# A change to a kernel

A Trainium2 kernel in Tile. Each change is traced through the code before it is run; then its result is given, and at the end why.

## The inputs

From the reference program:

~~~python
kernel_name = 'mk_perceiver_d1_seqx_r2_412ca3'
~~~

The reference program's inputs, by name, type and shape:

~~~text
x: float32 [16, 64, 512]
ctx_1024: float32 [16, 512, 512]
mask_BxS2_bf1: bool [16, 512]
L0_xattn_g_x: float32 [512]
L0_xattn_b_x: float32 [512]
L0_xattn_g_l: float32 [512]
L0_xattn_b_l: float32 [512]
L0_xattn_w_q: float32 [512, 512]
L0_xattn_w_kv: float32 [512, 1024]
L0_xattn_w_out: float32 [512, 512]
L0_xattn_g_o: float32 [512]
L0_xattn_b_o: float32 [512]
L0_attn_Wq: float32 [512, 512]
L0_attn_Wk: float32 [512, 512]
L0_attn_Wv: float32 [512, 512]
L0_attn_Wo: float32 [512, 512]
L0_attn_lambda_q1: float32 [32]
L0_attn_lambda_k1: float32 [32]
L0_attn_lambda_q2: float32 [32]
L0_attn_lambda_k2: float32 [32]
L0_attn_ln_w: float32 [64]
L0_attn_ln_b: float32 [64]
L0_ffn_w_gate: float32 [1408, 512]
L0_ffn_w_up: float32 [1408, 512]
L0_ffn_w_down: float32 [512, 1408]
~~~

## The kernel

This version passes the check below. Parts that the changes do not touch are left out, as marked.

~~~python
import math
from contextlib import ExitStack
import concourse.bass as bass
import concourse.tile as tile
from concourse import mybir
from concourse.masks import make_identity
from concourse._compat import with_exitstack
F32 = mybir.dt.float32
F32R = mybir.dt.float32r
U32 = mybir.dt.uint32
U8 = mybir.dt.uint8
AF = mybir.ActivationFunctionType
# ... lines 13 to 18 left out
KC = D // P
B = 16
S = 64
N = 512
NJ = N // P
NT = B * S // P
# ... lines 25 to 37 left out
class Common:
    def __init__(self, ctx, tc):
# ... lines 40 to 53 left out
        self.x_mv = const.tile([P, NT, 3], F32, tag="x_mv", name="x_mv")
        self.x = [const.tile([P, D], F32, tag=f"x{t}", name=f"x{t}") for t in range(NT)]
        self.small = ctx.enter_context(tc.tile_pool(name="small", bufs=4))
        self.slots = ctx.enter_context(tc.tile_pool(name="slots", bufs=1))
        self.ps_mm = ctx.enter_context(tc.tile_pool(name="ps_mm", bufs=3, space=PSUM))
# ... lines 59 to 71 left out
    def slot(self, n, name, dt=F32R, shape=(P, KC, D)):
        return self.slots.tile(list(shape), dt, tag=f"s{n}", name=name)
    def mm(self, name):
        return self.ps_mm.tile([P, D], F32, tag="mm", name=name)
    def tr(self, name):
        return self.ps_mm.tile([P, D], F32, tag="mm", name=name)
# ... lines 78 to 93 left out
    def split(self, hi, lo, src, by=None):
        self.nc.scalar.copy(hi, src)
        (by or self.nc.vector).tensor_tensor(lo, src, f32(hi), ALU.subtract)
    def rstd(self, var, n, eps, scale, name):
        nc = self.nc
        r = self.small.tile([P, n], F32, tag=f"rstd{n}", name=f"rstd_{name}")
        nc.gpsimd.tensor_scalar(r, var, scale, eps, ALU.mult, ALU.add)
# ... lines 101 to 120 left out
    def shifted(self, dst, src, mv):
        self.nc.scalar.activation(dst, src, AF.Identity, bias=mv[:, 2:3], scale=mv[:, 1:2])
# ... lines 123 to 130 left out
    def fp4_steps(self, pool, w, n, name, first=None, second=None, tag="q_e"):
# ... lines 132 to 151 left out
        nc.scalar.activation(e, e, AF.Relu, bias=self.mmagic, scale=MAGIC)
# ... lines 153 to 160 left out
class Scratch:
    def __init__(self, ctx, tc):
# ... lines 163 to 165 left out
        self.q = [dram(f"q_d{g}", [P, KC, GT * P]) for g in range(NT // GT)]
        self.k = [dram(f"k_d{g}", [P, KC, GT * P]) for g in range(NT // GT)]
        self.v = [dram(f"v_d{p}", [P, D]) for p in range(NT)]
# ... lines 169 to 180 left out
        for c, (at, n) in enumerate(CHUNKS):
            for w, name in (("g", "w_gate"), ("u", "w_up")):
                self.jobs += [(w, c, k, i[name][k * P : (k + 1) * P, at : at + n]) for k in range(KC)]
        for c, (at, n) in enumerate(CHUNKS):
# ... lines 185 to 196 left out
    def finish(self, all=False):
# ... lines 198 to 216 left out
class Context:
# ... lines 218 to 264 left out
    def low(self, b, c):
        if b < B:
            hi, lo = (t[:, c, :] for t in self.done[b])
            by = (self.cm.nc.vector, self.cm.nc.gpsimd)[c % 2]
            by.tensor_tensor(lo, self.raw[:, c, :], f32(hi), ALU.subtract)
class CrossWeights:
# ... lines 271 to 284 left out
    def turn(self):
        cm, nc = self.cm, self.cm.nc
        n = len(self.NAMES) * KC
        pt = cm.tr("vec_t")[:, :n]
        nc.tensor.transpose(pt, self.rows, cm.ident[:n, :n])
        nc.scalar.copy(self.vec, pt)
# ... lines 291 to 341 left out
def _latents(ctx, tc, cm, sc, i, cw, cx, sa):
    nc = tc.nc
    pool = ctx.enter_context(tc.tile_pool(name="l_1", bufs=1, reuse_waits="tile"))
    groups = [range(g * GT, (g + 1) * GT) for g in range(NT // GT)]
# ... lines 346 to 363 left out
    def low(name, w, k, by=None):
        by = by or (nc.vector, nc.gpsimd)[k % 2]
        by.tensor_tensor(w[1][:, k, :], raws[name, k], f32(w[0][:, k, :]), ALU.subtract)
    def split(name, w, *ks):
        for k in ks:
            high(name, w, k)
            low(name, w, k)
# ... lines 371 to 379 left out
        by = nc.vector if p < GT else nc.gpsimd
# ... lines 381 to 385 left out
    def turn(p):
        g, n = divmod(p, GT)
        if n == 0:
            lns[g] = tuple(
                pool.tile([P, KC, GT * P], F32R, tag=f"ln{h}", bufs=2, name=f"ln{h}_{g}") for h in "hl"
            )
        pt = cm.tr(f"lt_{p}")
        cm.transpose_chunks(pt, zs.pop(p), KC)
        rows[p] = pool.tile([P, KC, P], F32, tag="ln", bufs=2, name=f"ln_{p}")
        for k in range(KC):
            weigh(nc.scalar, rows[p][:, k, :], pt[:, k * P : (k + 1) * P], k)
    def weigh(engine, out, src, k):
        by, plus = cw.gl[:, k : k + 1], cw.bl[:, k : k + 1]
        if engine is nc.scalar:
            engine.activation(out, src, AF.Identity, bias=plus, scale=by)
        else:
            engine.tensor_scalar(out, src, by, plus, ALU.mult, ALU.add)
    class Piece:
# ... lines 404 to 410 left out
        def turn(self, p):
            for k in range(2):
                c = 2 * self.n + k
                nc.tensor.transpose(
                    self.ps[:, k, p * P : (p + 1) * P], zs[p][:, c * P : (c + 1) * P], cm.ident
                )
# ... lines 417 to 454 left out
    def scale(name, *ks):
        for k in ks:
            nc.scalar.mul(raws[name, k], raws[name, k], cw.gx[:, k : k + 1])
# ... lines 458 to 481 left out
    def heads(g, what, w, dst, scale, bias=None):
        hi, lo = chunks(g)
        st = pool.tile([P, KC, GT * P], F32, tag=f"{what}st", name=f"{what}st_{g}")
        def take(m, ps):
            if bias is None:
                nc.scalar.copy(st[:, m, :], ps)
            else:
                nc.scalar.activation(
                    st[:, m, :], ps, AF.Identity, bias=bias[:, m : m + 1], scale=scale
# ... lines 491 to 555 left out
    cw.turn()
# ... lines 557 to 562 left out
    for p in range(GT):
        for piece in pieces:
            piece.turn(p)
    busy(2)
    low("k", w_k, 0, nc.vector)
# ... lines 568 to 572 left out
    low("k", w_k, 1, nc.vector)
# ... lines 574 to 581 left out
    for k in (2, 3):
        low("k", w_k, k, nc.vector)
    for k in range(KC):
        high("q", w_q, k)
    for k in range(KC):
        low("q", w_q, k, nc.vector)
# ... lines 588 to 597 left out
    for k in range(KC):
        during(3 + k, high, "v", w_v, k)
        during((4, 4, 7, 7)[k], low, "v", w_v, k)
        during(7 + k, bias, "v", k)
    during(12, bias_sum, "v", cw.bv, 1.0)
    for n in range(2, NT):
        at = 10 * (n // 2 - 1) + (4 if n < 4 else 0)
# ... lines 605 to 611 left out
    for j in range(NJ):
        during(14 + j, cx.stats, 0, j)
        during(15 + j, scale, "k", j)
# ... lines 615 to 617 left out
        during(24 + j, low, "k", cw.w_k, j)
        during(25 + j, scale, "v", j)
        during(31 + j, centre, "v", j)
        during(32 + j, high, "v", cw.w_v, j)
        during(33 + j, low, "v", cw.w_v, j)
        during(34 + j, cx.high, 0, j)
        during(35 + j, cx.low, 0, j)
# ... lines 625 to 634 left out
    for g, _ in enumerate(groups):
        heads(g, "k", w_k, sc.k, 1.0)
        heads(g, "q", w_q, sc.q, S**-0.5, cw.bq)
        if g + 1 < len(groups):
            for p in groups[g + 1]:
                turn(p)
# ... lines 641 to 644 left out
def cross_attention(tc, cm, sc, i, cw, cx, w1, w2, att, quant):
# ... lines 646 to 687 left out
    def mask(b):
        if b < B:
            nc.scalar.activation(
                masks[b % 2][:, S : S + N], state[b]["mu"], AF.Identity, bias=cm.masked, scale=MASKED
# ... lines 692 to 741 left out
    def softmax(b, a):
# ... lines 743 to 746 left out
        for r, ps in enumerate(st.pop(("sim", a))):
# ... lines 748 to 754 left out
            nc.scalar.activation(
                pr, pr, AF.Exp, bias=least, scale=-1.0, accum_out=st["tot"][:, t : t + 1]
            )
    def turn(b, a, r):
        st = state[b]
        pt = cm.tr(f"prt_{b}_{a}_{r}")
        cm.transpose_chunks(pt, st["pr", a][:, r, columns_of(r)[1]], NJ)
        turned(b, a, r, pt)
# ... lines 763 to 820 left out
        oh = w1.tile([P, KC, P], F32R, tag="oh", name=f"oh_{p}")
# ... lines 822 to 831 left out
    def out_product(p):
        oh, ol = state.pop(("oT", p))
        po = cm.mm(f"po_{p}")
        cm.product(
            po, lambda k: (oh[:, k, :], ol[:, k, :], w_o[0][:, k, :], w_o[1][:, k, :]), range(KC)
        )
        state["po", p] = po, cm.moments(po, f"o_{p}")
    def out_norm(p):
        po, mv = state.pop(("po", p))
        z = w2.tile([P, D], F32, tag="one", name=f"oz_{p}")
        cm.normalize(z, po, f"o_{p}", mv)
        state["oz", p] = z
    def out_add(p):
        z = state.pop(("oz", p))
        nc.gpsimd.tensor_tensor(z, z, rows_o["g_o"], ALU.mult)
        nc.gpsimd.tensor_tensor(z, z, rows_o["b_o"], ALU.add)
        nc.gpsimd.tensor_tensor(cm.x[p], cm.x[p], z, ALU.add)
    def out_moments(p):
        cm.shift(cm.x[p], f"a_{p}", cm.x_mv[:, p, :])
# ... lines 851 to 869 left out
    for b in range(B):
# ... lines 871 to 880 left out
        if b >= 4 and b % 2 == 0:
            out_moments((b - 4) // 2)
# ... lines 883 to 885 left out
        cx.low(b + 1, 0)
# ... lines 887 to 900 left out
        cx.low(b + 1, 1)
# ... lines 902 to 915 left out
        cx.low(b + 1, 2)
        cx.high(b + 1, 3)
        tick()
        values(b, 0)
        cx.every(b + 1)
        cx.low(b + 1, 3)
        cx.stats(b + 2, 0)
        tick()
        if last:
            att.split("Wq", 3)
            att.load("Wv")
        values(b, 1)
        begin(b + 1)
        latents_values(b + 1)
        cx.fetch(b + 2, 2)
        cx.stats(b + 2, 1)
        tick()
        if last:
            att.norm(0)
            att.split("Wk", 0, 1)
        turn(b, 0, 0)
        turn(b, 0, 1)
        scores(b, 1)
        softmax(b, 1)
        around(b + 2, 0, 1)
        if done is not None:
            out_product(done)
        tick()
        values(b, 2)
        cx.fetch(b + 2, 3)
        cx.stats(b + 2, 2)
        tick()
        if done is not None:
            out_norm(done)
            out_add(done)
        if b == 0:
            weight_o(0)
            weight_o(1)
        if b == 2:
            att.sa.load()
        if b == 5:
            att.sa.work()
        if last:
            att.split("Wk", 2, 3)
            att.load("Wo")
            att.turn(0)
        values(b, 3)
        cx.stats(b + 2, 3)
        cx.spread(b + 2)
        mask(b + 1)
        if b == 0:
            weight_o(2)
            weight_o(3)
        quant.tick()
        cx.load(b + 3)
    turn_both(B - 1)
    turn_latents(B - 1)
    att.product(0, "Wq")
    att.split("Wv", 0, 1)
    att.split("Wv", 2, 3)
    finish(B - 1)
    att.rope(0, "Wq")
    att.norm(1)
    att.product(0, "Wk")
    att.rope(0, "Wk")
    out_turn(NT - 1)
    att.product(0, "Wv")
    out_moments(NT - 2)
    att.end(0)
    att.high("Wo", *range(KC))
    att.product(1, "Wq")
    att.cosines(1, "Wq")
    att.sum(0)
    att.mix(0)
    att.product(1, "Wk")
    att.sines(1, "Wq")
    att.add(1, "Wq")
    att.product(1, "Wv")
    att.values(1)
    att.cosines(1, "Wk")
    att.sines(1, "Wk")
    att.add(1, "Wk", nc.vector)
    att.norm(2)
    out_product(NT - 1)
    att.low("Wo", 0, 1)
    out_norm(NT - 1)
    att.low("Wo", 2, 3)
    att.end(1)
    assert not quant.active and not quant.jobs
    return {2: lambda: out_add(NT - 1), 3: lambda: out_moments(NT - 1)}
def by_half(t):
    return t.rearrange("p (c h) d -> p h c d", h=2)
class SelfAttention:
    RAW = {"Wq": 10, "Wk": 11, "Wv": 10, "Wo": 11}
    HOME = {"Wq": 6, "Wk": 0, "Wv": 8, "Wo": 2}
    def __init__(self, cm, i, sa, w1, w2):
        self.cm, self.nc, self.i, self.sa, self.w1, self.w2 = cm, cm.nc, i, sa, w1, w2
        self.W, self.st = {}, {}
    def load(self, name):
        raw = self.st[name, "raw"] = self.cm.slot(self.RAW[name], f"{name}r", F32)
        self.nc.sync.dma_start(raw, self.i[name].rearrange("(k p) n -> p k n", p=P))
    def split(self, name, *ks):
        for k in ks:
            self.high(name, k)
            self.low(name, k)
    def high(self, name, *ks):
        if ks[0] == 0:
            at = self.HOME[name]
            self.W[name] = self.cm.slot(at, f"{name}h"), self.cm.slot(at + 1, f"{name}l")
        for k in ks:
            self.nc.scalar.copy(self.W[name][0][:, k, :], self.st[name, "raw"][:, k, :])
    def low(self, name, *ks):
        hi, lo = self.W[name]
        for k in ks:
            (self.nc.vector, self.nc.gpsimd)[k % 2].tensor_tensor(
                lo[:, k, :], self.st[name, "raw"][:, k, :], f32(hi[:, k, :]), ALU.subtract
            )
    def norm(self, t):
        cm = self.cm
        z = self.w2.tile([P, D], F32, tag="tri", bufs=3, name=f"z_{t}")
        cm.shifted(z, cm.x[t], cm.x_mv[:, t, :])
        self.st["z", t] = z
    def turn(self, t):
        cm, w2 = self.cm, self.w2
        pt = cm.ps_av.tile([P, D], F32, tag="av", name="zt_1") if t == 1 else cm.tr(f"zt_{t}")
        cm.transpose_chunks(pt, self.st.pop(("z", t)), KC)
        zh = w2.tile([P, KC, P], F32R, tag="two_h", bufs=2, name=f"zh_{t}")
        zl = w2.tile([P, KC, P], F32R, tag="two_l", bufs=2, name=f"zl_{t}")
        cm.split(zh, zl, pt.rearrange("p (k n) -> p k n", n=P))
        self.st["zT", t] = zh, zl
    def product(self, t, name):
        zh, zl = self.st["zT", t]
        ps = self.cm.two(f"{name}_{t}")[:, 0, :] if name == "Wk" else self.cm.mm(f"{name}_{t}")
        wh, wl = self.W[name]
        self.cm.product(
            ps, lambda k: (zh[:, k, :], zl[:, k, :], wh[:, k, :], wl[:, k, :]), range(KC)
        )
        self.st["ps", t, name] = ps
    def values(self, t):
        v = self.st["v", t] = self.w1.tile([P, 2, KC, S], F32, tag="v", bufs=4, name=f"v_{t}")
        ps = self.st.pop(("ps", t, "Wv")).rearrange("p (c h d) -> p c h d", h=2, d=S)
        for e in range(2):
            for h in range(2):
                self.nc.scalar.copy(v[h * S : (h + 1) * S, e], ps[e * S : (e + 1) * S, :, h, :])
    def rope(self, t, name):
        self.cosines(t, name)
        self.sines(t, name)
        self.add(t, name)
    def cosines(self, t, name):
        sa = self.sa
        c = self.w1.tile([P, D], F32, tag="prT", bufs=4, name=f"rc_{name[1]}_{t}")
        by_head = (t.rearrange("p (g n) -> p g n", n=HEAD_DIM) for t in (c, self.st["ps", t, name]))
        cos = sa.cos.unsqueeze(1).to_broadcast([P, D // HEAD_DIM, HEAD_DIM])
        self.nc.vector.tensor_tensor(next(by_head), next(by_head), cos, ALU.mult)
        self.st[name[1], t] = c
    def sines(self, t, name):
        nc, G = self.nc, D // HEAD_DIM
        s = self.w1.tile([P, D], F32, tag="o", bufs=2, name=f"rs_{name[1]}_{t}")
        sin = self.sa.sin.rearrange("p (n two) -> p n two", two=2)
        turned, pairs = (
            t.rearrange("p (g n two) -> p g n two", g=G, two=2) for t in (s, self.st.pop(("ps", t, name)))
        )
        for n in range(2):
            nc.vector.tensor_tensor(
                turned[:, :, :, n],
                pairs[:, :, :, 1 - n],
                sin[:, :, n].unsqueeze(1).to_broadcast([P, G, HEAD_DIM // 2]),
                ALU.mult,
            )
        self.st["sines", t, name] = s
    def add(self, t, name, by=None):
        c = self.st[name[1], t]
        (by or self.nc.gpsimd).tensor_tensor(c, c, self.st.pop(("sines", t, name)), ALU.add)
# ... lines 1089 to 1129 left out
    def exp(self, t):
        ex = self.st["ex", t]
        self.nc.scalar.activation(ex, ex, AF.Exp, scale=HEAD_DIM**-0.25)
    def sum(self, t):
        nc = self.nc
        sm = self.st["sm", t] = self.cm.small.tile([P, 16], F32, tag="sm", name=f"sm_{t}")
        nc.vector.tensor_reduce(sm, self.st["ex", t], AX.X, ALU.add)
        nc.vector.reciprocal(sm, sm)
        second = sm.rearrange("p (h two c) -> p h two c", h=2, two=2)[:, :, 1, :]
        nc.vector.tensor_scalar_mul(second, second, self.sa.neglam)
    def mix(self, t):
        nc = self.nc
        ex, sm = self.st.pop(("ex", t)), self.st.pop(("sm", t))
        nc.vector.tensor_tensor(ex, ex, sm.unsqueeze(2).to_broadcast([P, 16, S]), ALU.mult)
        w = self.st["w", t] = self.w1.tile([P, 8, S], F32, tag="k1", name=f"w_{t}")
        both = ex.rearrange("p (h two c) t -> p h two c t", h=2, two=2)
        (nc.vector if t == NT - 1 else nc.gpsimd).tensor_tensor(
            w.rearrange("p (c h) t -> p h c t", h=2), both[:, :, 0], both[:, :, 1], ALU.add
        )
    def turn_w(self, t):
        cm, nc = self.cm, self.nc
        w = self.st.pop(("w", t))
        pt = cm.tr(f"wt_{t}") if t else cm.ps_av.tile([P, D], F32, tag="av", name="wt_0")
        cm.transpose_chunks(pt, w.rearrange("p h t -> p (h t)"), KC)
        wT = self.st["wT", t] = self.w2.tile([P, KC, P], F32, tag="four0", name=f"wT_{t}")
        nc.scalar.copy(wT, pt.rearrange("p (c n) -> p c n", n=P))
    def weigh(self, t):
        v, wT = self.st.pop(("v", t)), self.st.pop(("wT", t))
        even = self.cm.ps_av.tile([P, D], F32, tag="av", name=f"o_{t}_0")
        po = self.st["po", t] = [
            ps[:, : KC * S].rearrange("p (c d) -> p c d", d=S)
            for ps in (even, self.cm.tr(f"o_{t}_1"))
        ]
        for c in range(KC):
            for h in range(2):
                rows = slice(h * S, (h + 1) * S)
                for e in range(2):
                    cols = slice(e * S, (e + 1) * S)
                    self.nc.tensor.matmul(
                        po[h][cols, c, :],
                        lhsT=wT[rows, c, cols],
                        rhs=v[rows, e, c, :],
                        start=True,
                        stop=True,
                    )
    def squares(self, t):
        o = self.st["o", t] = self.w1.tile([P, 8, S], F32, tag="oh", name=f"on_{t}")
        for h, po in enumerate(self.st["po", t]):
            self.nc.scalar.activation(by_half(o)[:, h], po, AF.Square)
    def rms(self, t):
        cm = self.cm
        ms = cm.small.tile([P, 8], F32, tag="ms", name=f"ms_{t}")
        self.nc.vector.tensor_reduce(ms, self.st["o", t], AX.X, ALU.add)
        self.st["r", t] = cm.rstd(ms, 8, RMS_EPS, 1.0 / S, f"o_{t}")
    def scale(self, t):
        r = self.st.pop(("r", t)).unsqueeze(2).to_broadcast([P, 8, S])
        for h, po in enumerate(self.st.pop(("po", t))):
            self.nc.vector.tensor_tensor(
                by_half(self.st["o", t])[:, h], po, by_half(r)[:, h], ALU.mult
            )
    def turn_o(self, t):
        cm, nc, sa = self.cm, self.nc, self.sa
        o = self.st.pop(("o", t))
        pt = cm.tr(f"ot_{t}")
        cm.transpose_chunks(pt, o.rearrange("p h d -> p (h d)"), KC)
        oT = self.w2.tile([P, KC, P], F32, tag="ol", name=f"oT_{t}")
        nc.scalar.activation(
            oT,
            pt.rearrange("p (k n) -> p k n", n=P),
            AF.Identity,
            bias=sa.lnwb[:, 1:2],
            scale=sa.lnwb[:, 0:1],
        )
        oh, ol = (
            self.w1.tile([P, KC, P], F32R, tag="pr", bufs=2, name=f"o{h}_{t}") for h in "hl"
        )
        nc.scalar.copy(oh, oT)
        self.st["oT", t] = oh, ol, oT
    def low_o(self, t):
        oh, ol, oT = self.st["oT", t]
        self.nc.vector.tensor_tensor(ol, oT, f32(oh), ALU.subtract)
    def out(self, t):
        cm = self.cm
        oh, ol, _ = self.st.pop(("oT", t))
        ps = cm.two(f"wo_{t}")[:, 0, :] if t < NT - 3 else cm.mm(f"wo_{t}")
        wh, wl = self.W["Wo"]
        cm.product(
            ps, lambda k: (oh[:, k, :], ol[:, k, :], wh[:, k, :], wl[:, k, :]), range(KC)
        )
        self.nc.vector.tensor_tensor(cm.x[t], ps, cm.x[t], ALU.add)
    def end(self, n):
        self.turn_qk(n)
        if n:
            self.turn_w(n - 1)
        if n + 1 < NT:
            self.turn(n + 1)
        if n > 1:
            self.turn_o(n - 2)
        self.scores(n)
        if n:
            self.weigh(n - 1)
            self.squares(n - 1)
        else:
            self.values(0)
        self.softmax(n, range(1))
        if n:
            self.rms(n - 1)
        self.softmax(n, range(1, 2))
        self.exp(n)
        if n > 1:
            self.low_o(n - 2)
    def rest(self, ff, last):
        first, second = (ff.norm_steps(t) for t in range(2))
        norms = iter(first[:2] + second[:1] + first[2:4] + second[1:2] + first[4:] + second[2:])
        parts = {3: (0, 1, 1), 4: (0, 3, 1), 5: (1, 2, 0), 6: (0, 2, 0), 7: (1, 2, 0)}
        def steps(n, part):
            for _ in range(parts[n][part] if n in parts else 0):
                next(norms)()
        for n in range(2, NT):
            self.product(n, "Wq")
            self.cosines(n, "Wq")
            self.scale(n - 2)
            self.sum(n - 1)
            self.product(n, "Wk")
            if n == NT - 1:
                ff.weights(("g", 1))
            self.mix(n - 1)
            self.sines(n, "Wq")
            self.add(n, "Wq")
            self.product(n, "Wv")
            if n == NT - 1:
                ff.weights(("u", 1), ("d", 0))
            self.values(n)
            if n + 1 < NT:
                self.norm(n + 1)
            self.cosines(n, "Wk")
            self.sines(n, "Wk")
            steps(n, 0)
            self.add(n, "Wk", self.nc.vector)
            if n == NT - 1:
                ff.turn(0)
            if n > 2:
                self.out(n - 3)
            last.get(n, lambda: None)()
            if n == 2:
                ff.weights(("g", 0), ("u", 0))
            steps(n, 1)
            self.end(n)
            steps(n, 2)
        assert not list(norms)
        self.scale(NT - 2)
        self.sum(NT - 1)
        self.out(NT - 3)
        ff.gate((0, 0))
        self.mix(NT - 1)
        ff.up((0, 0))
        ff.gated((0, 0))
        self.turn_o(NT - 2)
        self.low_o(NT - 2)
        ff.turn(1)
        ff.gate((0, 1))
        self.turn_w(NT - 1)
        ff.quantise((0, 0))
        ff.weights(("d", 1))
        ff.gate((1, 0))
        self.weigh(NT - 1)
        self.squares(NT - 1)
        self.rms(NT - 1)
        self.out(NT - 2)
        ff.weights(("g", 2))
        ff.up((0, 1))
        self.scale(NT - 1)
        ff.hidden((0, 1))
        ff.up((1, 0))
        self.turn_o(NT - 1)
        self.low_o(NT - 1)
        ff.hidden((1, 0))
        ff.turn_h((0, 0))
        self.out(NT - 1)
        ff.weights(("u", 2), ("d", 2))
        self.cm.in_order()
class FeedForward:
    def __init__(self, tc, cm, sc, w1, w2, out):
        self.tc, self.cm, self.nc, self.sc, self.out = tc, cm, tc.nc, sc, out
        self.w1, self.w2 = w1, w2
        self.W, self.st = {}, {}
        self.steps = [(t, c) for t in range(2) for c in range(2)] + [(t, 2) for t in range(2)]
        self.steps += [(t, c) for t in range(2, NT) for c in range(len(CHUNKS))]
    def weights(self, *names):
        at = {
            ("g", 0): (4, 5),
            ("u", 0): (10, 11),
            ("d", 0): (6, 7),
            ("g", 1): (0, 1),
            ("u", 1): (8, 9),
            ("d", 1): (4 * ["prT"], ["o", "o", "q_hl"]),
            ("g", 2): (["four1", "four2"], 4 * ["v"]),
            ("u", 2): (2, 3),
            ("d", 2): (["pr", "oh"], ["pr", "q_e"]),
        }
        bufs = {"prT": 4, "v": 4, "o": 2, "pr": 2}
        for w, c in names:
            src = self.sc.dn[c] if w == "d" else self.sc.gu[w, c]
            _, _, nk, n = src.shape
            for h, home in enumerate(at[w, c]):
                chunks = self.W[w, c, h] = []
                if isinstance(home, int):
                    pieces = [(self.cm.slot(home, f"{w}T{c}{h}", F32R, (P, nk, n)), nk)]
                else:
                    pieces = []
                    for x, tag in enumerate(home):
                        many = 2 if tag in ("four1", "four2", "q_hl", "pr") else 1
                        t = self.w1.tile(
                            [P, many, n], F32R, tag=tag, bufs=bufs.get(tag, 1), name=f"{w}T{c}{h}_{x}"
                        )
                        pieces.append((t, many))
                for t, many in pieces:
                    k = len(chunks)
                    self.nc.sync.dma_start(f32(t), src[:, h, k : k + many])
                    chunks += [t[:, x, :] for x in range(many)]
    def norm(self, t):
        for step in self.norm_steps(t):
# ... lines 1352 to 1362 left out
    def turn(self, t):
        cm, w2 = self.cm, self.w2
        pt = cm.ps_av.tile([P, D], F32, tag="av", name=f"xt_{t}") if t < 2 else cm.tr(f"xt_{t}")
        cm.transpose_chunks(pt, self.st.pop(("z", t)), KC)
        both = w2.tile([P, 2, KC, P], F32R, tag=f"fx{t % 2}", name=f"fx_{t}")
        cm.split(both[:, 0], both[:, 1], pt.rearrange("p (k n) -> p k n", n=P))
        self.st["x", t] = both[:, 0], both[:, 1]
# ... lines 1370 to 1464 left out
    def step(self, n):
# ... lines 1466 to 1470 left out
        if s:
            self.up(s)
            self.hidden(s)
            if s[1] == 2 and 2 <= s[0] < NT - 2:
# ... lines 1475 to 1479 left out
        if s and (s == (1, 2) or (s[1] == 1 and 2 <= s[0] < NT - 1)):
            self.turn(s[0] + 1)
# ... lines 1482 to 1494 left out
    w1 = ctx.enter_context(tc.tile_pool(name="work_1", bufs=1, reuse_waits="tile"))
    ff = FeedForward(tc, cm, sc, w1, w2, out)
    att = SelfAttention(cm, i, sa, w1, w2)
# ... lines 1498 to 1500 left out
_INS = {
# ... lines 1502 to 1516 left out
    "Wo": "L0_attn_Wo",
# ... lines 1518 to 1539 left out
def kernel(**inputs):
# ... lines 1541 to 1548 left out
    for name in ("Wq", "Wk", "Wv", "Wo"):
# ... lines 1550 to 1567 left out
~~~

## The check

Each version is built for the chip and then run in the instruction-level simulator with its race detector on. The run must end, and the outputs must be finite and agree with the reference within bounds. A version can fail by a data race, a semaphore race, a deadlock, NaN or inf, wrong values, a read of memory that it has not written, or a refusal by the build. The simulator fills memory that was never written with NaN and refuses most reads of bytes that still belong to an earlier tile. Tile gives a tile its slot at its first write; tiles of one tag take their slots in the order in which the code first writes them, while other ready work may be reordered; a deadlock over slots is found when the kernel is built.

## Change 1, to the kernel above

~~~diff
--- before.py
+++ after.py
@@ -996,13 +996,14 @@
     att.sines(1, "Wk")
     att.add(1, "Wk", nc.vector)
     att.norm(2)
-    out_product(NT - 1)
-    att.low("Wo", 0, 1)
-    out_norm(NT - 1)
-    att.low("Wo", 2, 3)
+    att.low("Wo", *range(KC))
     att.end(1)
     assert not quant.active and not quant.jobs
-    return {2: lambda: out_add(NT - 1), 3: lambda: out_moments(NT - 1)}
+    def out_last():
+        out_product(NT - 1)
+        out_norm(NT - 1)
+        out_add(NT - 1)
+    return {2: out_last, 3: lambda: out_moments(NT - 1)}
 def by_half(t):
     return t.rearrange("p (c h) d -> p h c d", h=2)
 class SelfAttention:
~~~

### Trace

1. Hunks, in order.
   - Removed in the tail of `cross_attention`: `out_product(NT - 1)`, `out_norm(NT - 1)`, and the split between `low("Wo", 0, 1)` and `low("Wo", 2, 3)`.
   - Added: `att.low("Wo", *range(KC))`, which touches slots 2, 3 and 11.
   - Added: `out_last`, returned under key 2. It touches `state["oT", 7]` (tags `oh` and that of `ol`), `w_o`, PSUM tag `mm`, tag `one` and `cm.x[7]`.

2. `low("Wo", *range(4))`. The old calls covered k = 0, 1 and 2, 3; the new one covers 0 to 3. The engine is still vector for even k and gpsimd for odd k. All operands are SBUF tiles, so gpsimd can reach them. `att.high("Wo", *range(KC))` ran earlier and defined `self.W["Wo"]`. The values are unchanged.

3. Does that call now take slot 3 too early? `high` writes only the slot 2 tile, so the first write of slot 3 is in `low`. It used to follow `out_product(7)` and now precedes it. The home of `w_o` is in left-out lines, so whether it is slot 3 is undecided. Slots 4 and 5 are rewritten by `ff.weights(("g", 0), ("u", 0))`, which at n = 2 comes after `last.get(n, ...)()`. A home there would be safe.

4. When does `out_last` run? `rest` walks n = 2..7 and `last.get(n, lambda: None)()` fires key 2 at n = 2. Before it the code issues `att.end(1)`, then for n = 2 the products Wq, Wk and Wv, `scale(0)`, `sum(1)`, `mix(1)`, `values(2)`, `norm(3)` and both rope parts. The closure holds `state`, so the names resolve. `out_add(7)` stays before `out_moments(7)` at n = 3, and `norm(7)` comes at n = 6. The data flow into `cm.x[7]` is sound.

5. Who reuses the inputs of `out_product(7)` meanwhile? Its hi operand is `oh = w1.tile([P, KC, P], F32R, tag="oh", name=f"oh_{p}")`. The pool is `work_1` with `bufs=1`, and no override is on that line, so tag `oh` has one slot.
   `end(1)` has n = 1, so it runs `self.weigh(0)` and `self.squares(0)`. `squares` creates `self.w1.tile([P, 8, S], F32, tag="oh", name=f"on_{t}")` and writes it with an ACT Square.
   Old order: the matmuls of `out_product(7)` read `oh_7`, then `end(1)` writes `on_0`. New order: `end(1)` writes `on_0` first, and the last readers of `oh_7` come one round later. `on_0` cannot receive the slot until those later matmuls release it.

6. Can the late matmuls be pulled forward? They need `po_7`, a tile of tag `mm` with three buffers, first written in code order. Before it come `o_0_1` (via `cm.tr` in `weigh(0)`), `Wq_2` and `Wv_2`; `Wk_2` uses `cm.two`.
   `o_0_1` is read by `squares(0)` and finally by `scale(0)`. `scale(0)` needs `rms(0)`, which reads `on_0`. So `o_0_1` stays held while `on_0` waits. `Wq_2` and `Wv_2` take the other two buffers, and `po_7` is the fourth claim.
   With buffers taken in rotation, `po_7` would need that of `o_0_1`, and the ring is closed: `on_0` waits for `oh_7`, `oh_7` for `po_7`, `po_7` for `o_0_1`, `o_0_1` for `on_0`.

7. Correction to step 6: a free pool may give `po_7` the buffer of `Wq_2` or `Wv_2`. `Wq_2` is freed by `cosines(2)` and `sines(2)` on vector, behind the blocked `rms(0)`. `Wv_2` is freed by the ACT copies of `values(2)`, behind the blocked Square. Escape therefore requires the scheduler to move the n = 2 reads of `Wv_2` on ACT or of `Wq_2` on DVE ahead of the blocked instructions. Ready work may be reordered unless `self.cm.in_order()` at the end of `rest`, whose body is in left-out lines, forbids it, so from the printed lines the ring is not proved on every schedule. If any engine keeps code order there, nothing frees.

8. Other tags. `oT_0` with tag `ol` in `turn_o(0)` comes in `end(2)`, after `out_last`. `oz_7` with tag `one` is now written later and read at once by `out_add`; other users of `one` are left out. `v` has four buffers and holds v_0, v_1 and v_2. None of these closes a further ring.

9. Could it instead give wrong data? The slot is withheld until the readers of `oh_7` finish, so the Square cannot overwrite `oh_7`. A race, a stale read and wrong values are closed by that. The arithmetic is the same.

10. Weighing: the operands, values and x order hold. The one serious finding is the single `oh` slot, claimed by `squares(0)` in `end(1)` while its old tile is still owed to `out_product(7)`, with `mm` held by the blocked chain. The forecast is a slot deadlock found at build, with some chance that reordering escapes it.

Verdict before the run: it deadlocks (chance of passing: 32 in 100).

### Result

The version deadlocked.

~~~text
DeadlockException: Deadlock detected!
Tile gT00_7218 (needed by I-7219, InstDMACopy from kernel.py::1349) is waiting for a slot of tag 's4' of pool 'slots' (bufs=1); all of that tag's slots are held by woh_1162.
Tile on_0_7112 (needed by I-7113, InstActivation from kernel.py::1179) is waiting for a slot of tag 'oh' of pool 'work_1' (bufs=1); all of that tag's slots are held by oh_7_6857.
Tile po_7_7194 (needed by I-7195, InstMatmult from kernel.py::89) is waiting for a slot of tag 'mm' of pool 'ps_mm' (bufs=3); all of that tag's slots are held by Wq_2_7127, Wv_2_7168, o_0_1_7095.
If the tiles on a line above must be live at the same time, raise bufs= for their tag or give some of them another tag.
  line 1565, in kernel: with _tile.TileContext(nc, schedule_with_timeline_sim=True) as tc:
~~~

## Trying a fix

Steps 5 and 6 found it. `on_0_7112` waits for `oh_7_6857` in tag `oh`; `po_7_7194` waits for `mm`, held by `Wq_2_7127`, `Wv_2_7168` and `o_0_1_7095`. The `s4` line follows: `woh_1162` still awaits the late product. `on_0` needs a slot independent of `oh_7`.

~~~diff
--- before.py
+++ after.py
@@ -1175,5 +1175,6 @@
                     )
     def squares(self, t):
-        o = self.st["o", t] = self.w1.tile([P, 8, S], F32, tag="oh", name=f"on_{t}")
+        tag, bufs = ("oh", 1) if t else ("v", 4)
+        o = self.st["o", t] = self.w1.tile([P, 8, S], F32, tag=tag, bufs=bufs, name=f"on_{t}")
         for h, po in enumerate(self.st["po", t]):
             self.nc.scalar.activation(by_half(o)[:, h], po, AF.Square)
~~~

`on_0` takes one of the four `v` slots, where `v_0`, `v_1` and `v_2` are its only neighbours, and it needs the same 512 fp32 values per partition. `scale(0)` can then free `o_0_1`, and `po_7` gets its buffer. `on_1` comes after `out_last`, and `turn_o(0)` ends `on_0` well before `ff.weights` claims all four `v` slots. The remaining risk is a left-out user of `oh`, `ol` or `v`; it looks small, so a pass is expected. Chance of passing: 86 in 100.

The patched version passed the check.

The run confirms that giving `on_0` a `v` slot ends the ring; the patched version was not run on a chip. The patch cures the fault for the check and keeps the whole deferral. It gives up one of the four `v` slots while `on_0` lives. That `v_0`, `v_1` and `v_2` are "its only neighbours" rested partly on left-out lines: the pass shows no deadlock there, not the full list of users.

## Why change 1 failed

The rule from the message and the check is that a tile takes its slot at its first write, and only when the accesses of that slot's old holder are done; it closes the ring here because `self.cm.in_order()` keeps each engine in code order. Before the change, `out_product(NT - 1)` stood before `att.end(1)`, so the reads of the old `oh` tile and the claim of its own `mm` buffer both came before `squares(0)` asked for the slot.

On a chip. The build stops while the instructions are being ordered, so no program exists and nothing reaches a chip.

The trace in hindsight. Steps 5 and 6 decided it: the single `oh` slot and the late `mm` claim.

Step 7 is false in "If any engine keeps code order there, nothing frees". By its own count, one freed buffer is enough: `Wv_2` is freed by ScalarE copies and `Wq_2` by vector reads, so both must be stuck. The result settles its doubt about reordering: neither buffer was freed.

It also settles part of step 3: `woh` sits in `s4`; the slot of the low half stays unprinted. Step 8's `one` tag rested on left-out lines, is not in the message, and did not stop the patched version.

To carry over. When a call that last reads a tile is deferred past other code, list every tile of the same tag first written in between. If the tag's slots can run out, check whether every slot that the deferred call itself claims, in PSUM or SBUF, can be had while those writers wait.
